# A change to a kernel

A Trainium2 kernel in Tile. Each change is traced through the code before it is run; then its result is given, and at the end why.

## The inputs

The reference program's inputs, by name, type and shape:

~~~text
x: float32 [384, 1024]
src: int32 [6528]
dst: int32 [6528]
edge_type_5: int32 [6528]
L0_gnn_edge_type_weights: float32 [4]
L0_gnn_wq: float32 [1024, 1024]
L0_gnn_bq: float32 [1024]
L0_gnn_wk: float32 [1024, 1024]
L0_gnn_bk: float32 [1024]
L0_gnn_wv: float32 [1024, 1024]
L0_gnn_bv: float32 [1024]
L0_gnn_wiq: float32 [1024, 1024]
L0_gnn_biq: float32 [1024]
L0_gnn_wik: float32 [1024, 1024]
L0_gnn_bik: float32 [1024]
L0_gnn_wiv: float32 [1024, 1024]
L0_gnn_biv: float32 [1024]
L0_gnn_wo: float32 [1024, 1024]
L0_gnn_bo: float32 [1024]
~~~

## The kernel

This version passes the check below. Parts that the changes do not touch are left out, as marked.

~~~python
from contextlib import ExitStack
import concourse.bass as bass
import concourse.tile as tile
from concourse import mybir
from concourse.masks import make_identity
from concourse._compat import with_exitstack
F32 = mybir.dt.float32
F32R = mybir.dt.float32r
I32 = mybir.dt.int32
F16 = mybir.dt.float16
PSC = 32768.0
BF16 = mybir.dt.bfloat16
AF = mybir.ActivationFunctionType
OP = mybir.AluOpType
AX = mybir.AxisListType
N, D, NT, KT, NP = 384, 1024, 3, 8, 8
E = 6528
EC = E // 128
CELLS = N * N
EPS = 1e-5
@with_exitstack
def gnn_kernel(ctx: ExitStack, tc: tile.TileContext, x, edges, erows, etw, wq, wk, wv, wiq, wik, wiv, wo,
               bcol, bo, out):
    nc = tc.nc
    const = ctx.enter_context(tc.tile_pool(name="const", bufs=1))
    big = ctx.enter_context(tc.tile_pool(name="big", bufs=1))
    wpool = ctx.enter_context(tc.tile_pool(name="wpool", bufs=4))
    work = ctx.enter_context(tc.tile_pool(name="work", bufs=2))
    psum = ctx.enter_context(tc.tile_pool(name="psum", bufs=2, space=bass.MemoryType.PSUM))
    dram = ctx.enter_context(tc.tile_pool(name="dram", bufs=1, space=bass.MemoryType.DRAM))
    ctx.enter_context(tc.manual_schedule())
    EB = 6
    WARM = (20, 6, 0)
    NTAB, RNG = 3, EC // 3
    JI = [0, 1, 3, 5, 8, 11, 14, RNG]
    DETECTS = (0, 3, 6, 2, 2, 2, 4, 4, 4, 2, 2, 2, 2, 2, 2, 2)
    ACT, DVE, POOL, SP = nc.scalar, nc.vector, nc.gpsimd, nc.sync
    def bank(tag):
        return psum.tile([128, 512], F32, tag=tag, name=tag, bufs={"g": 3, "a": 1, "s": 4}[tag])
    def home(tag, dtype=F32, n=KT * N):
        return big.tile([128, n], dtype, tag=tag, name=tag)
    chunks = [(n, m) for n in ("v", "q", "k") for m in range(8)]
    chunks += [("iv", j) for j in range(8)]
    for p in range(8):
        chunks += [("iq", p), ("ik", p)]
    chunks += [("o", k) for k in range(8)]
    NCH = len(chunks)
    W = {"v": wv, "q": wq, "k": wk, "iq": wiq, "ik": wik, "iv": wiv, "o": wo}
    units = [[0], [1], [2], [3], [4, 5], [6, 7]] + [[c, c + 1] for c in range(8, 32, 2)]
    unit_of = {c: i for i, u in enumerate(units) for c in u}
    WO = NCH - 8
    raw, whl = {}, {}
    def load(w):
        if w < NCH:
            n, m = chunks[w]
            raw[w] = wpool.tile([128, D], F32, tag="raw", name="raw", bufs=8)
            SP.dma_start(raw[w], W[n][m])
    cols = const.tile([128, 200], F32, name="cols")
    ncol = [0]
    def col(n=1):
        c = ncol[0]
        ncol[0] += n
        return cols[:, c:c + n]
    l1 = const.tile([128, 56], F32, name="l1")
    l1h = l1.bitcast(BF16).rearrange("p (c two) -> p c two", two=2)[:, :, 1]
    t_u, u_u, e_u, pw = col(18), col(18), col(18), col(4)
    u_g = {n: col() for n in ("iq", "ik", "o")}
    t_g = {n: col() for n in ("iq", "ik", "o")}
    def wscale(w):
        n = chunks[w][0]
        if n in u_g:
            return u_g[n]
        return u_u[:, unit_of[w]:unit_of[w] + 1]
    def planes_of(w):
        t = wpool.tile([128, 2, D], F16, tag="whl", name="whl", bufs=8)
        whl[w] = t[:, 0, :], t[:, 1, :]
    def hi(w, eng=None, c=slice(0, D)):
        if w < NCH:
            if w not in whl:
                planes_of(w)
            if eng is None:
                ACT.activation(whl[w][0][:, c], raw[w][:, c], AF.Copy, scale=wscale(w))
            else:
                eng.tensor_scalar(whl[w][0][:, c], raw[w][:, c], wscale(w), None, op0=OP.mult)
    def lo(w, eng=None, c=slice(0, D)):
        if w < NCH:
            (eng or DVE).scalar_tensor_tensor(whl[w][1][:, c], raw[w][:, c], wscale(w), whl[w][0][:, c],
                                              op0=OP.mult, op1=OP.subtract)
    def own_sum(c):
        planes_of(c)
        ACT.activation(whl[c][1].bitcast(BF16), raw[c], AF.Abs, accum_out=l1[:, c:c + 1])
    def pow2(dst, src, floor):
        DVE.tensor_scalar(dst.bitcast(I32), src.bitcast(I32), 0x7F800000, None, op0=OP.bitwise_and)
        DVE.tensor_scalar(dst, dst, floor, 2.0 ** -14, op0=OP.max, op1=OP.mult)
    def bound_mm(i):
        ps = bank("a" if i < 2 else "s")
        for j, c in enumerate(units[i]):
            nc.tensor.matmul(ps[:, 0:1], ones.to_broadcast([128, 128]), l1h[:, c:c + 1],
                             start=(j == 0), stop=(j == len(units[i]) - 1))
        return ps
    def bound_scale(i, ps):
        t, u, e = (a[:, i:i + 1] for a in (t_u, u_u, e_u))
        pow2(t, ps[:, 0:1], 1.0e-30)
        DVE.reciprocal(u, t)
        DVE.tensor_scalar(e, t, 2.0 ** -10, None, op0=OP.mult)
    scans = [(n, m) for n in ("iq", "ik", "o") for m in range(8)]
    sbuf = {}
    def scan_load(i):
        if 0 <= i < 24:
            n, m = scans[i]
            sbuf[i] = wpool.tile([128, D], F32, tag="scan", name="scan", bufs=3)
            SP.dma_start(sbuf[i], W[n][m])
    def scan_sum(i):
        if 0 <= i < 24:
            t = sbuf.pop(i)
            ACT.activation(t, t, AF.Abs, accum_out=l1[:, 32 + i:33 + i])
    xall = home("F", n=NT * D)
    xt = [xall[:, t * D:(t + 1) * D] for t in range(NT)]
    xna = home("D", n=NT * D)
    xn = [xna[:, t * D:(t + 1) * D] for t in range(NT)]
    ert = work.tile([128, N], F32, tag="e", name="er", bufs=EB)
    er = ert[:, :2 * EC].bitcast(I32)
    bc = const.tile([128, 48], F32, name="bc")
    ew = const.tile([128, 4], F32, name="ew")
    ed = const.tile([128, 3 * EC], I32, name="ed")
    SP.dma_start(ew, etw.partition_broadcast(128))
    for t in range(NT):
        if t == 2:
            load(0)
        SP.dma_start(xt[t], x[t * 128:(t + 1) * 128, :])
    SP.dma_start(er, erows)
    load(1)
    SP.dma_start(ed, edges)
    SP.dma_start(bc, bcol)
    for c in range(2, 7):
        load(c)
    ident = const.tile([128, 128], F32, name="ident")
    make_identity(nc, ident)
    upper = const.tile([128, 128], F32, name="upper")
    epsc, sq, dump, onec = (col() for _ in range(4))
    w8 = col(12)
    ones = onec.bitcast(BF16)[:, 0:1]
    EPSC = 2.0 ** -22
    DVE.memset(epsc, EPS * EPSC)
    ACT.activation(sq, epsc, AF.Exp)
    edge = const.tile([128, 4, EC], F32, name="edge")
# ... lines 147 to 149 left out
    tabs = [dram.tile([CELLS + 128, 1], F32, name=f"tab{g}") for g in range(NTAB)]
    ma = const.tile([128, NT, N], F32, name="ma")
    krow = dram.tile([EC, 128], F32, name="krow")
    zero = work.tile([128, N], F32, tag="e", name="zero", bufs=EB)
# ... lines 154 to 157 left out
        POOL.affine_select(upper, upper, pattern=[[1, 128]], compare_op=OP.is_gt, fill=0.0, base=0,
                           channel_multiplier=-1)
        POOL.iota(dump.bitcast(I32), pattern=[[0, 1]], base=CELLS, channel_multiplier=1)
        POOL.tensor_copy(w8[:, 8:9], dump.bitcast(I32))
        POOL.memset(zero, 0.0)
    def mask_fill():
        POOL.memset(ma, -3.0e38)
        for j in range(NT):
            POOL.tensor_scalar(ma[:, j, j * 128:(j + 1) * 128], ident, 3.0e38, -3.0e38, op0=OP.mult, op1=OP.add)
    def table_clear(g):
        SP.dma_start(tabs[g][:CELLS, :].rearrange("(j p m) o -> p j (m o)", p=128, m=N),
                     zero[:, None, :].to_broadcast([128, NT, N]))
    def mask_keys():
        POOL.tensor_copy(ed.bitcast(F32), ed)
        POOL.tensor_scalar(tmpe[:, 0, :], tmpe[:, 0, :], float(N), None, op0=OP.mult)
        POOL.tensor_tensor(key, tmpe[:, 0, :], tmpe[:, 1, :], OP.add)
    def softplus_a():
        DVE.tensor_scalar(w8[:, 0:4], ew, 0.0, None, op0=OP.max)
        DVE.scalar_tensor_tensor(w8[:, 4:8], ew, -1.0, ew, op0=OP.mult, op1=OP.min)
    def softplus_b():
        ACT.activation(w8[:, 4:8], w8[:, 4:8], AF.Exp)
        ACT.activation(w8[:, 4:8], w8[:, 4:8], AF.Ln, bias=1.0)
        ACT.activation(sq, epsc, AF.Sqrt)
    def softplus_c():
        DVE.tensor_tensor(w8[:, 4:8], w8[:, 4:8], w8[:, 0:4], OP.add)
        DVE.tensor_scalar(w8[:, 4:8], w8[:, 4:8], 8.0, 1.0e-37, op0=OP.mult, op1=OP.max)
# ... lines 184 to 189 left out
    krt = work.tile([128, N], F32, tag="e", name="kr", bufs=EB)
    kf = ert[:, :2 * EC]
    def key_rows():
        POOL.tensor_copy(kf, er)
        POOL.tensor_scalar(kf[:, :EC], kf[:, :EC], float(N), None, op0=OP.mult)
        POOL.tensor_tensor(krt[:, :EC], kf[:, :EC], kf[:, EC:], OP.add)
        SP.dma_start(krow.rearrange("c j -> (c j)").rearrange("(p e) -> p e", p=128), krt[:, :EC])
    rows = {}
    PA = 6
    sc_order = [r * RNG + j for j in range(RNG) for r in range(NTAB)]
    def parts(g):
        return [(r * RNG + g * PA, min(r * RNG + (g + 1) * PA, (r + 1) * RNG)) for r in range(NTAB)]
    krv = {}
    def key_load(g, s):
        if s == 0:
            krv[g] = work.tile([128, 2 * NT * N], F32, tag="pt", name="rows")
        c0, c1 = parts(g)[s]
# ... lines 207 to 210 left out
    def mask_base():
        for j in range(NT):
            d = work.tile([128, N], F32, tag="e", name="d", bufs=EB)
# ... lines 214 to 216 left out
    def mask_detect(c):
        jk = work.tile([128, 128], BF16, tag="junk", name="junk", bufs=2)
        DVE.scalar_tensor_tensor(jk, rows[c], key[:, c:c + 1], upper,
                                 op0=OP.is_equal, op1=OP.mult, accum_out=cnt[:, c:c + 1])
    def mask_index(j0, j1):
        k, n, i, t0 = (a.rearrange("p (r j) -> p r j", r=NTAB)[:, :, j0:j1] for a in (key, cnt, idx, tmpe[:, 0, :]))
        DVE.scalar_tensor_tensor(t0, n, 2.0 * CELLS, k, op0=OP.mult, op1=OP.add)
        DVE.tensor_scalar(i, t0, w8[:, 8:9], None, op0=OP.min)
# ... lines 225 to 238 left out
    def mask_load(g):
        assert nsc[0] == EC
        if g % 2 == 0:
            mbt["t"] = work.tile([128, 2, NT, N], F32, tag="pt", name="mbs")
        mbt[g] = mbt["t"][:, g % 2, :, :]
        POOL.dma_start(mbt[g], tabs[g][:CELLS, :].rearrange("(j p m) o -> p j (m o)", p=128, m=N))
    def mask_select(g):
        DVE.copy_predicated(ma, mbt[g].bitcast(I32), mbt[g])
    hT = home("A", F16, 2 * KT * N).rearrange("p (a k n) -> p a k n", a=2, k=KT)
    lnt = work.tile([128, N], F32, tag="e", name="lnt", bufs=EB)
    lps = {}
    def lcol(t, i, n=1):
        return lnt[:, 24 * t + i:24 * t + i + n]
    def ln_bn(t, h):
        DVE.bn_stats(lnt[:, 80 + 12 * t + 6 * h:86 + 12 * t + 6 * h], xt[t][:, h * 512:(h + 1) * 512])
    def ln_aggr(t):
        DVE.bn_aggr(lcol(t, 0, 2), lnt[:, 80 + 12 * t:92 + 12 * t].rearrange("p (a b) -> p a b", a=2))
        ACT.activation(lcol(t, 2), lcol(t, 1), AF.Sqrt, bias=epsc, scale=EPSC)
        POOL.tensor_scalar(lcol(t, 3), lcol(t, 1), EPSC, EPS * EPSC, op0=OP.mult, op1=OP.add)
    def ln_rstd(t):
        root, vq, inv, rstd = (lcol(t, i) for i in (2, 3, 4, 5))
        DVE.reciprocal(inv, root)
        DVE.scalar_tensor_tensor(root, vq, inv, root, op0=OP.mult, op1=OP.add)
        DVE.reciprocal(rstd, root)
        DVE.tensor_scalar(lcol(t, 6), lcol(t, 0), rstd, -1.0, op0=OP.mult, op1=OP.mult)
    def ln_norm(t, c0, c1, eng):
        src, dst = xt[t][:, c0:c1], xn[t][:, c0:c1]
        if eng is ACT:
            ACT.activation(dst, src, AF.Identity, bias=lcol(t, 6), scale=lcol(t, 5))
        else:
            eng.tensor_scalar(dst, src, lcol(t, 0), lcol(t, 5), op0=OP.subtract, op1=OP.mult)
    def ln_sub(t, c0, c1):
        POOL.tensor_tensor(xn[t][:, c0:c1], xt[t][:, c0:c1], lcol(t, 0).to_broadcast([128, c1 - c0]), OP.subtract)
    def ln_mul(t, c0, c1):
        POOL.tensor_tensor(xn[t][:, c0:c1], xn[t][:, c0:c1], lcol(t, 5).to_broadcast([128, c1 - c0]), OP.mult)
    def ln_turn(t, half):
        ps = lps[t, half] = bank("s" if t < 2 else "g")
# ... lines 276 to 278 left out
    def hblk(t, half, s):
        return hT[:, s, half * 4:half * 4 + 4, t * 128:(t + 1) * 128]
    def ln_hi(t, half, eng=ACT):
        ps = lps[t, half].rearrange("p (k n) -> p k n", k=4)
        if eng is ACT:
            ACT.activation(hblk(t, half, 0), ps, AF.Relu)
        else:
            eng.tensor_scalar(hblk(t, half, 0), ps, 0.0, None, op0=OP.max)
    def ln_lo(t, half):
        DVE.scalar_tensor_tensor(hblk(t, half, 1), lps[t, half].rearrange("p (k n) -> p k n", k=4), 0.0,
                                 hblk(t, half, 0), op0=OP.max, op1=OP.subtract)
    def warm(n):
        for i in range(n):
            ps = bank("g")
            nc.tensor.transpose(ps[:, :128], ident, ident)
# ... lines 294 to 327 left out
    lo(0, c=slice(0, 512))
# ... lines 329 to 331 left out
    lo(0, c=slice(512, D))
# ... lines 333 to 336 left out
    mask_keys()
    def mm3(ps, lhi, llo, rhi, rlo, first, last):
        nc.tensor.matmul(ps, lhi, rhi, start=first, stop=False)
        nc.tensor.matmul(ps, lhi, rlo, start=False, stop=False)
        nc.tensor.matmul(ps, llo, rhi, start=False, stop=last)
    def colmm(ps, w, src, k):
        h, l = whl[w]
        mm3(ps[:, :N], h[:, k * 128:(k + 1) * 128], l[:, k * 128:(k + 1) * 128],
            src[:, 0, k, :], src[:, 1, k, :], k == 0, k == KT - 1)
    def first_group(ps):
        def part(a, b, n0, n1):
            for k in range(KT):
                nc.tensor.matmul(ps[:, n0:n1], whl[0][a][:, k * 128:(k + 1) * 128], hT[:, b, k, n0:n1],
                                 start=(a == b == k == 0), stop=(a == 0 and b == 1 and k == KT - 1))
# ... lines 351 to 355 left out
        for t in range(2):
            for h in range(2):
                ln_lo(t, h)
        part(1, 0, 0, 256)
        own_sum(1)
        slot_pe(0, 2)
        part(0, 1, 0, 256)
        part(0, 0, 256, N)
        hi(1)
        lo(1)
        for h in range(2):
            ln_lo(2, h)
        part(1, 0, 256, N)
        slot_pe(0, 5)
        part(0, 1, 256, N)
    vkF = home("B").rearrange("p (k n) -> p k n", k=KT)
    vT = home("C", F16, 2 * KT * N).rearrange("p (a k n) -> p a k n", a=2, k=KT)
    qT = home("E", F16, 2 * KT * N).rearrange("p (a k n) -> p a k n", a=2, k=KT)
    fl = {"v": vkF, "k": vkF}
    pl = {"v": vT, "q": qT}
    BI = {"q": 0, "k": 1, "v": 2, "iq": 3, "ik": 4, "iv": 5}
    amax = {n: col(8) for n in "vqk"}
    top = {n: col() for n in "vqk"}
    t_x, u_x, B_x, a_x = ({n: col() for n in "vqk"} for _ in range(4))
    bsum = col(3)
    smx8 = col(8)
    ba = {"q": col(8), "k": col(8)}
    t_A, u_A, t_out, nscale, cc, smx = (col() for _ in range(6))
    sA, bA = col(8), col(8)
    def bias(n):
        return bc[:, BI[n] * 8:BI[n] * 8 + 8]
    def evict(n, m, w, ps):
        ACT.activation(fl[n][:, m, :], ps[:, :N], AF.Identity, bias=bias(n)[:, m:m + 1],
                       scale=e_u[:, unit_of[w]:unit_of[w] + 1])
    def absmax(n, m):
        (DVE if (n, m) in AMX else POOL).tensor_reduce(amax[n][:, m:m + 1], fl[n][:, m, :], axis=AX.X, op=OP.max, apply_absolute_value=True)
    AMX = {(n, m) for n in "vqk" for m in range(8)}
    def x_top(n):
        DVE.tensor_reduce(top[n], amax[n], axis=AX.X, op=OP.max)
    def x_turn(n):
        ps = bank("s")
        nc.tensor.transpose(ps[:, :128], top[n].to_broadcast([128, 128]), ident)
        return ps
    def x_scale(n, ps):
        DVE.tensor_reduce(top[n], ps[:, :128], axis=AX.X, op=OP.max)
        pow2(t_x[n], top[n], 1.0e-3)
        DVE.reciprocal(u_x[n], t_x[n])
    def x_hi(n, k):
        DVE.tensor_scalar(pl[n][:, 0, k, :], fl[n][:, k, :], u_x[n], None, op0=OP.mult)
    def x_lo(n, k):
        DVE.scalar_tensor_tensor(pl[n][:, 1, k, :], fl[n][:, k, :], u_x[n], pl[n][:, 0, k, :],
                                 op0=OP.mult, op1=OP.subtract)
    def bias_sums():
        for i, n in enumerate(("iq", "ik", "iv")):
            ACT.activation(smx8, bias(n), AF.Abs, accum_out=bsum[:, i:i + 1])
    def bias_mm():
        ps = bank("s")
        nc.tensor.matmul(ps[:, 0:3], ones.to_broadcast([128, 128]),
                         bsum.bitcast(BF16).rearrange("p (c two) -> p c two", two=2)[:, :, 1], start=True, stop=True)
        DVE.tensor_copy(bsum, ps[:, 0:3])
    def g_mm(n):
        i = 32 + 8 * ("iq", "ik", "o").index(n)
        ps = bank("s")
        nc.tensor.matmul(ps[:, 0:8], ones.to_broadcast([128, 128]), l1h[:, i:i + 8], start=True, stop=True)
        return ps
    def g_scale(n, ps):
        DVE.tensor_reduce(smx, ps[:, 0:8], axis=AX.X, op=OP.max)
        if n != "o":
            i = "qk".index(n[1])
            DVE.tensor_scalar(B_x[n[1]], u_x[n[1]], 2.0 ** -15, None, op0=OP.mult)
            DVE.scalar_tensor_tensor(smx, bsum[:, i:i + 1], B_x[n[1]], smx, op0=OP.mult, op1=OP.add)
        pow2(t_g[n], smx, 1.0e-30 if n == "o" else 1.0e-3)
        DVE.reciprocal(u_g[n], t_g[n])
        if n != "o":
            DVE.scalar_tensor_tensor(a_x[n[1]], u_x[n[1]], 2.0 ** -15, u_g[n], op0=OP.mult, op1=OP.mult)
            DVE.tensor_scalar(ba[n[1]], bias(n), a_x[n[1]], None, op0=OP.mult)
    def common_scale():
        DVE.tensor_tensor(cc, a_x["q"], a_x["k"], OP.mult)
        DVE.reciprocal(nscale, cc)
        DVE.tensor_scalar(nscale, nscale, -0.125, None, op0=OP.mult)
    def mask_scale(j):
        DVE.tensor_scalar(ma[:, j, :], ma[:, j, :], cc, -3.0e38, op0=OP.mult, op1=OP.max)
    U0 = unit_of[24]
    bob = {}
    def ao_scale():
        DVE.tensor_reduce(smx, t_u[:, U0:U0 + 4], axis=AX.X, op=OP.max)
        DVE.tensor_scalar(smx, smx, t_x["v"], 2.0 ** 30, op0=OP.mult, op1=OP.mult)
        DVE.tensor_tensor(smx, smx, bsum[:, 2:3], OP.add)
        pow2(t_A, smx, 1.0e-30)
        DVE.reciprocal(u_A, t_A)
        DVE.tensor_scalar(pw[:, 0:1], u_A, t_x["v"], None, op0=OP.mult)
        for i in range(2):
            DVE.tensor_scalar(sA[:, i:8:2], t_u[:, U0:U0 + 4], pw[:, 0:1], None, op0=OP.mult)
        DVE.tensor_scalar(bA, bias("iv"), u_A, None, op0=OP.mult)
    def out_scale():
        DVE.tensor_tensor(t_out, t_A, t_g["o"], OP.mult)
    own_at = {0: [2], 1: [3, 4], 2: [5, 6], 3: [7, 8], 4: [9]}
    hi_at = {1: [2], 2: [3], 3: [4, 5], 4: [6], 5: [7]}
    bnd_at = {(0, 2): 1, (0, 5): 2, (1, 5): 3, (2, 5): 4, (3, 5): 5, (5, 5): 6}
    for c in range(10, 32):
        own_at[c - 5] = [c]
    for c in range(8, 34):
        hi_at[c - 2] = [c]
    for i in range(7, len(units)):
        bnd_at[units[i][0] - 3, 5] = i
    SCAN0 = 8
    pend, post = [], []
    def flush(q):
        while q:
            q.pop(0)()
    def slot_head(w):
        flush(pend)
        for c in hi_at.get(w, []):
            hi(c)
        for c in own_at.get(w, []):
            own_sum(c)
        scan_sum(w - SCAN0)
        for c in hi_at.get(w, []):
            lo(c)
        flush(post)
        load(w + 7)
        scan_load(w - SCAN0 + 3)
    def slot_mid(w, k):
        if (w, k) in bnd_at:
            bound_scale(bnd_at[w, k], bound_mm(bnd_at[w, k]))
    X_AT = {9: "v", 17: "q", 25: "k"}
    PL_AT = {}
    for i in range(8):
        PL_AT.setdefault(11 + i, []).append(("v", i))
        for n, s in (("q", 19), ("k", 27)):
            PL_AT.setdefault(s + (0, 1, 2, 2, 3, 3, 4, 4)[i], []).append((n, i))
    def slot_extra(w):
        if w in X_AT:
            x_top(X_AT[w])
        for n, k in PL_AT.get(w, []):
            x_hi(n, k)
            x_lo(n, k)
        if w == 0:
            mask_values()
        if w == 12:
            ACT.activation(sq, epsc, AF.Exp)
        if w < NTAB:
            table_clear(w)
        if 3 <= w < 6:
            key_load(1, w - 3)
        if 9 <= w < 12:
            key_load(2, w - 9)
        if w == 13:
            mask_fill()
        if w == 16:
            mask_base()
        if w == 6:
            bias_sums()
        if w < 24:
            detects(DETECTS[w] if w < 16 else 2)
        if w >= 3:
            scatters(2)
        if w >= 29:
            mask_load(w - 29)
        if w == 29:
            bob["b"] = wpool.tile([128, D], F32, tag="scan", name="scan", bufs=3)
            SP.dma_start(bob["b"], bo.partition_broadcast(128))
        if w >= 31:
            for t in range(NT):
                POOL.tensor_tensor(xt[t], xt[t], bob["b"], OP.add)
    def slot_pe(w, k):
        slot_mid(w, k)
        if w == 7 and k == 3:
            bias_mm()
        if k == 1 and w - 1 in X_AT:
            x_scale(X_AT[w - 1], x_turn(X_AT[w - 1]))
        if k == 5 and w == 18:
            ps = g_mm("iq")
            post.append(lambda: g_scale("iq", ps))
        if k == 5 and w == 26:
            ps = g_mm("ik")
            post.append(lambda: g_scale("ik", ps))
            post.append(common_scale)
        if k == 5 and w == 28:
            post.append(ao_scale)
    w = 0
    for n in ("v", "q", "k"):
        if n == "q":
            fl["q"] = home("D").rearrange("p (k n) -> p k n", k=KT)
        for m in range(8):
            slot_head(w)
            slot_extra(w)
            ps = bank("g")
            if w == 0:
                first_group(ps)
            else:
                for k in range(KT):
                    colmm(ps, w, hT, k)
                    slot_pe(w, k)
            pend.append(lambda n=n, m=m, w=w, ps=ps: (evict(n, m, w, ps), absmax(n, m)))
            w += 1
    pl["k"] = home("A", F16, 2 * KT * N).rearrange("p (a k n) -> p a k n", a=2, k=KT)
    vhl = home("D", F16, NT * 2 * NP * 2 * 64).rearrange("p (t h s d) -> p t h s d", t=NT, h=2 * NP, s=2)
    def v2_evict(u, t, ps):
        a = ps[:, :256].rearrange("p (a b) -> p a b", a=4)
        h, l = (vhl[:, t, 4 * u:4 * u + 4, s, :] for s in range(2))
        ACT.activation(h, a, AF.Copy, scale=2.0 ** -15)
        DVE.scalar_tensor_tensor(l, a, 2.0 ** -15, h, op0=OP.mult, op1=OP.subtract)
    for u in range(4):
        for t in range(NT):
            ps = bank("g")
            for k in range(KT):
                if (t, k) in ((0, 0), (1, 4)):
                    slot_head(w + t)
                    slot_extra(w + t)
                h, l = (a[:, k % 4 * 256:k % 4 * 256 + 256] for a in whl[w + k // 4])
                mm3(ps[:, :256], vT[:, 0, k, t * 128:(t + 1) * 128], vT[:, 1, k, t * 128:(t + 1) * 128], h, l,
                    k == 0, k == KT - 1)
                if t != 1:
                    slot_pe(w + t // 2, k)
            pend.append(lambda u=u, t=t, ps=ps: v2_evict(u, t, ps))
            if t == 1:
                flush(pend)
        w += 2
    kT = pl["k"]
    aoT = home("B", F16, 2 * KT * N).rearrange("p (a k n) -> p a k n", a=2, k=KT)
    qk2 = {}
    gps = {}
    tasks, early = [], pend
    now = [-1]
    W0 = w
    def qk_evict(w):
        n, p = chunks[w]
        g = n[1]
        f = work.tile([128, N], F32, tag="f", name="f", bufs=2)
        ACT.activation(f, gps.pop(w)[:, :N], AF.Identity, bias=ba[g][:, p:p + 1], scale=2.0 ** -15)
        t = qk2[g, p] = work.tile([128, 2, N], F16, tag=g + "2", name=g + "2", bufs=3)
        DVE.tensor_copy(t[:, 0, :], f)
        DVE.tensor_tensor(t[:, 1, :], f, t[:, 0, :], OP.subtract)
    LOPOOL = ()
    def qk_head(w):
        hi(w + 2)
        lo(w + 2, POOL if w + 2 in LOPOOL else None)
        load(w + 7)
    def fill_qk():
        nonlocal w
        for p in range(8):
            for n in ("iq", "ik"):
                tasks.append(lambda w=w: qk_head(w))
                if now[0] < 0:
                    flush(early)
                    flush(tasks)
                gps[w] = bank("g")
                for k in range(KT):
                    colmm(gps[w], w, qT if n == "iq" else kT, k)
                    if now[0] < 0:
                        more(w, k)
                    yield 3
                early.append(lambda w=w: qk_evict(w))
                w += 1
    def more(w, k):
        if k == 1 and w - W0 < 3:
            mask_select(w - W0)
        if k == 4 and w - W0 == 2:
            for j in range(NT):
                mask_scale(j)
        if k == 5 and w == W0 + 2:
            ps = g_mm("o")
            early.append(lambda: g_scale("o", ps))
            early.append(out_scale)
    OT = [(0, 0), (0, 1), (1, 0), (1, 1), (2, 0), (2, 1)]
    oacc = {}
    def omm(a, k, c=(0, 512)):
        t, h = OT[a]
        hh, ll = (z[:, h * 512 + c[0]:h * 512 + c[1]] for z in whl[WO + k])
        mm3(oacc[a][:, c[0]:c[1]], aoT[:, 0, k, t * 128:(t + 1) * 128], aoT[:, 1, k, t * 128:(t + 1) * 128],
            hh, ll, k == 0, k == KT - 1)
    def o_step(k):
        return 3 * k + 9
    def wo_head(k):
        hi(WO + k)
        lo(WO + k)
        load(WO + k + 5)
    def fill_o():
        for k in range(2, 8):
            tasks.append(lambda k=k: wo_head(k))
        for k in range(7):
            for a in range(3):
                while now[0] < o_step(k):
                    yield 0
                if k == 0:
                    oacc[a] = bank("g")
                omm(a, k)
                yield 4
    J = 24
    ma_t = [ma[:, t, :] for t in range(NT)]
    sps, es, sts, pls, avs, aof = {}, {}, {}, {}, {}, {}
    ptv = []
    def pt_setup():
        for _ in range(2):
            f = work.tile([128, 2 * NT * N], F32, tag="pt", name="pt").bitcast(F16)
            ptv.extend(f[:, j * 6 * N:(j + 1) * 6 * N].rearrange("p (c n) -> p c n", c=6) for j in range(2))
    def do_S(j):
        p, t = divmod(j, 3)
        q, k = qk2["q", p], qk2["k", p]
        sps[j] = [bank("s"), bank("s")]
        for i, (a, b) in enumerate(((0, 0), (0, 1), (1, 0))):
            for o in range(2):
                r = slice(o * 64, o * 64 + 64)
                nc.tensor.matmul(sps[j][o][:, :N], q[r, a, t * 128:(t + 1) * 128], k[r, b, :],
                                 start=(i == 0), stop=(i == 2))
    def do_ttr(j, o):
        if o == 0:
            sts[j] = work.tile([128, 8], F32, tag="st", name="st", bufs=5)
            es[j] = [work.tile([128, N], F32, tag="e", name="e", bufs=EB) for _ in range(2)]
        DVE.tensor_tensor_reduce(es[j][o], sps[j][o][:, :N], ma_t[j % 3], nscale, 3.0e38, OP.add, OP.min,
                                 sts[j][:, o:o + 1])
    def do_exp(j, o):
        s = sts[j]
        ACT.activation(es[j][o], es[j][o], AF.Exp, bias=s[:, o:o + 1], scale=-1.0, accum_out=s[:, 2 + o:3 + o])
    def do_norm(j):
        DVE.reciprocal(sts[j][:, 4:6], sts[j][:, 2:4])
        DVE.tensor_scalar(sts[j][:, 4:6], sts[j][:, 4:6], PSC, None, op0=OP.mult)
    def do_hi(j, o):
        if o == 0:
            pls[j] = [work.tile([128, 2, N], F16, tag="pp", name="pp", bufs=6) for _ in range(2)]
        ACT.activation(pls[j][o][:, 0, :], es[j][o], AF.Copy, scale=sts[j][:, 4 + o:5 + o])
    def do_lo(j, o):
        DVE.scalar_tensor_tensor(pls[j][o][:, 1, :], es[j][o], sts[j][:, 4 + o:5 + o], pls[j][o][:, 0, :],
                                 op0=OP.mult, op1=OP.subtract)
    def do_turn(j, o):
        p, t = divmod(j, 3)
        SP.dma_start_transpose(ptv[(2 * p + o) % 4][:, :, t * 128:(t + 1) * 128],
                               pls[j][o].rearrange("p a n -> p (a n)"))
    TERMS = ((0, 0), (1, 0), (0, 1))
    def do_av(p):
        ps = avs[p] = bank("a")
        for k in range(3):
            for j, (sv, sp) in enumerate(TERMS):
                for o in range(2):
                    h = 2 * p + o
                    nc.tensor.matmul(ps[o * 64:o * 64 + 64, :N], vhl[:, k, h, sv, :], ptv[h % 4][:, 3 * sp + k, :],
                                     start=(k == 0 and j == 0), stop=(k == 2 and j == 2))
    def do_ao(p):
        f = aof[p] = work.tile([128, N], F32, tag="aof", name="aof")
        ACT.activation(f, avs.pop(p)[:, :N], AF.Identity, scale=sA[:, p:p + 1], bias=bA[:, p:p + 1])
        ACT.activation(aoT[:, 0, p, :], f, AF.Copy)
        (DVE if p == 7 else POOL).tensor_tensor(aoT[:, 1, p, :], f, aoT[:, 0, p, :], OP.subtract)
    gens = [fill_qk(), fill_o()]
    credit = [0.0]
    def fill(n):
        credit[0] += n
        while credit[0] > 0 and gens:
            try:
                c = next(gens[0])
            except StopIteration:
                gens.pop(0)
                continue
            if c == 0:
                credit[0] = 0.0
                return
            credit[0] -= c
    PRE, RATE = 84, 16
    fill(PRE)
    pt_setup()
    AVLAG = 6
    for j in range(J + 4):
        now[0] = j
        if j < J:
            do_S(j)
        fill(RATE / 2)
        fill(RATE / 2)
        if 0 <= j - AVLAG and (j - AVLAG) % 3 == 0 and (j - AVLAG) // 3 < 8:
            do_av((j - AVLAG) // 3)
        flush(early)
        if 0 <= j - 1 < J:
            for o in range(2):
                do_hi(j - 1, o)
        if j < J:
            do_ttr(j, 0)
            do_ttr(j, 1)
        if 0 <= j - 1 < J:
            for o in range(2):
                do_lo(j - 1, o)
        if j < J:
            do_exp(j, 0)
            do_exp(j, 1)
            do_norm(j)
        if 0 <= j - AVLAG and (j - AVLAG) % 3 == 0 and (j - AVLAG) // 3 < 8:
            do_ao((j - AVLAG) // 3)
        if 0 <= j - 1 < J:
            for o in range(2):
                do_turn(j - 1, o)
        flush(tasks)
    while gens:
        now[0] = 999
        fill(999)
    def finish(a, c=(0, 512)):
        t, h = OT[a]
        y = xall[:, t * D + h * 512 + c[0]:t * D + h * 512 + c[1]]
        DVE.scalar_tensor_tensor(y, oacc[a][:, c[0]:c[1]], t_out, y, op0=OP.mult, op1=OP.add)
        SP.dma_start(out[t * 128:(t + 1) * 128, h * 512 + c[0]:h * 512 + c[1]], y)
    for a in range(3, 6):
        oacc[a] = bank("s")
        for k in range(7):
            omm(a, k)
    for a in range(6):
        omm(a, 7)
        finish(a)
def kernel(x, src, dst, edge_type_5, L0_gnn_edge_type_weights, L0_gnn_wq, L0_gnn_bq, L0_gnn_wk, L0_gnn_bk,
           L0_gnn_wv, L0_gnn_bv, L0_gnn_wiq, L0_gnn_biq, L0_gnn_wik, L0_gnn_bik, L0_gnn_wiv, L0_gnn_biv,
           L0_gnn_wo, L0_gnn_bo):
    import numpy as np
    import concourse.bacc as bacc
    from concourse.bass_utils import run_bass_kernel_spmd
    def rows(w):
        return np.ascontiguousarray(np.asarray(w).reshape(8, 128, 8, 128).transpose(0, 3, 2, 1)).reshape(8, 128, 1024)
    def cols(w):
        return np.ascontiguousarray(np.asarray(w).T).reshape(8, 128, 1024)
    def units(w):
        t = np.ascontiguousarray(np.asarray(w).T).reshape(2, 4, 128, 4, 256)
        return np.ascontiguousarray(t.transpose(3, 0, 2, 1, 4)).reshape(8, 128, 1024)
    ins = {
        "x": np.asarray(x),
        "edges": np.ascontiguousarray(np.concatenate(
            [np.asarray(a).reshape(EC, 128).T for a in (src, dst, edge_type_5)], axis=1)),
        "erows": np.ascontiguousarray(np.concatenate([np.asarray(a).reshape(128, EC) for a in (src, dst)], axis=1)),
        "etw": np.asarray(L0_gnn_edge_type_weights),
        "wq": rows(L0_gnn_wq), "wk": rows(L0_gnn_wk), "wv": rows(L0_gnn_wv),
        "wiq": rows(L0_gnn_wiq), "wik": rows(L0_gnn_wik),
        "wiv": units(L0_gnn_wiv), "wo": cols(L0_gnn_wo),
        "bcol": np.ascontiguousarray(np.concatenate(
            [np.asarray(b).reshape(8, 128).T for b in (L0_gnn_bq, L0_gnn_bk, L0_gnn_bv, L0_gnn_biq, L0_gnn_bik, L0_gnn_biv)],
            axis=1)),
        "bo": np.asarray(L0_gnn_bo),
    }
    nc = bacc.Bacc("TRN2", target_bir_lowering=False, num_devices=1)
    arrays, args = {}, []
    for name, a in ins.items():
        arrays[f"in_{name}_dram"] = a
        args.append(nc.dram_tensor(f"in_{name}_dram", a.shape, mybir.dt.from_np(a.dtype), kind="ExternalInput").ap())
    args.append(nc.dram_tensor("out_0_dram", (N, D), F32, kind="ExternalOutput").ap())
    with tile.TileContext(nc) as tc:
        gnn_kernel(tc, *args)
    r = run_bass_kernel_spmd(nc, [arrays], core_ids=[0])
    return r.results[0]["out_0_dram"]
~~~

## The check

Each version is built for the chip and then run in the instruction-level simulator with its race detector on. The run must end, and the outputs must be finite and agree with the reference within bounds. A version can fail by a data race, a semaphore race, a deadlock, NaN or inf, wrong values, a read of memory that it has not written, or a refusal by the build. The simulator fills memory that was never written with NaN and refuses most reads of bytes that still belong to an earlier tile. Tile gives a tile its slot at its first write; tiles of one tag take their slots in the order in which the code first writes them, while other ready work may be reordered; a deadlock over slots is found when the kernel is built.

## Change 1, to the kernel above

~~~diff
--- before.py
+++ after.py
@@ -46,7 +46,7 @@
     chunks += [("o", k) for k in range(8)]
     NCH = len(chunks)
     W = {"v": wv, "q": wq, "k": wk, "iq": wiq, "ik": wik, "iv": wiv, "o": wo}
-    units = [[0], [1], [2], [3], [4, 5], [6, 7]] + [[c, c + 1] for c in range(8, 32, 2)]
+    units = [[0], [1], [2], [3], [4, 5], [6, 7]] + [[c, c + 1] for c in (8, 10, 12, 14, 24, 26, 28, 30)]
     unit_of = {c: i for i, u in enumerate(units) for c in u}
     WO = NCH - 8
     raw, whl = {}, {}
@@ -61,11 +61,11 @@
         c = ncol[0]
         ncol[0] += n
         return cols[:, c:c + n]
-    l1 = const.tile([128, 56], F32, name="l1")
+    l1 = const.tile([128, 64], F32, name="l1")
     l1h = l1.bitcast(BF16).rearrange("p (c two) -> p c two", two=2)[:, :, 1]
     t_u, u_u, e_u, pw = col(18), col(18), col(18), col(4)
-    u_g = {n: col() for n in ("iq", "ik", "o")}
-    t_g = {n: col() for n in ("iq", "ik", "o")}
+    u_g = {n: col() for n in ("k", "iq", "ik", "o")}
+    t_g = {n: col() for n in ("k", "iq", "ik", "o")}
     def wscale(w):
         n = chunks[w][0]
         if n in u_g:
@@ -89,6 +89,7 @@
     def own_sum(c):
         planes_of(c)
         ACT.activation(whl[c][1].bitcast(BF16), raw[c], AF.Abs, accum_out=l1[:, c:c + 1])
+    SMALL = 2.0 ** -100
     def pow2(dst, src, floor):
         DVE.tensor_scalar(dst.bitcast(I32), src.bitcast(I32), 0x7F800000, None, op0=OP.bitwise_and)
         DVE.tensor_scalar(dst, dst, floor, 2.0 ** -14, op0=OP.max, op1=OP.mult)
@@ -100,18 +101,18 @@
         return ps
     def bound_scale(i, ps):
         t, u, e = (a[:, i:i + 1] for a in (t_u, u_u, e_u))
-        pow2(t, ps[:, 0:1], 1.0e-30)
+        pow2(t, ps[:, 0:1], SMALL)
         DVE.reciprocal(u, t)
         DVE.tensor_scalar(e, t, 2.0 ** -10, None, op0=OP.mult)
-    scans = [(n, m) for n in ("iq", "ik", "o") for m in range(8)]
+    scans = [(n, m) for n in ("k", "iq", "ik", "o") for m in range(8)]
     sbuf = {}
     def scan_load(i):
-        if 0 <= i < 24:
+        if 0 <= i < 32:
             n, m = scans[i]
             sbuf[i] = wpool.tile([128, D], F32, tag="scan", name="scan", bufs=3)
             SP.dma_start(sbuf[i], W[n][m])
     def scan_sum(i):
-        if 0 <= i < 24:
+        if 0 <= i < 32:
             t = sbuf.pop(i)
             ACT.activation(t, t, AF.Abs, accum_out=l1[:, 32 + i:33 + i])
     xall = home("F", n=NT * D)
@@ -371,25 +372,36 @@
     vkF = home("B").rearrange("p (k n) -> p k n", k=KT)
     vT = home("C", F16, 2 * KT * N).rearrange("p (a k n) -> p a k n", a=2, k=KT)
     qT = home("E", F16, 2 * KT * N).rearrange("p (a k n) -> p a k n", a=2, k=KT)
-    fl = {"v": vkF, "k": vkF}
+    fl = {"v": vkF}
     pl = {"v": vT, "q": qT}
     BI = {"q": 0, "k": 1, "v": 2, "iq": 3, "ik": 4, "iv": 5}
     amax = {n: col(8) for n in "vqk"}
     top = {n: col() for n in "vqk"}
-    t_x, u_x, B_x, a_x = ({n: col() for n in "vqk"} for _ in range(4))
-    bsum = col(3)
+    t_x, u_x = ({n: col() for n in "vqk"} for _ in range(2))
+    B_x, a_x = ({n: col() for n in ("k", "iq", "ik")} for _ in range(2))
+    bsum = col(4)
+    ksc = col()
     smx8 = col(8)
-    ba = {"q": col(8), "k": col(8)}
+    ba = {n: col(8) for n in ("k", "iq", "ik")}
     t_A, u_A, t_out, nscale, cc, smx = (col() for _ in range(6))
     sA, bA = col(8), col(8)
     def bias(n):
         return bc[:, BI[n] * 8:BI[n] * 8 + 8]
     def evict(n, m, w, ps):
-        ACT.activation(fl[n][:, m, :], ps[:, :N], AF.Identity, bias=bias(n)[:, m:m + 1],
-                       scale=e_u[:, unit_of[w]:unit_of[w] + 1])
-    def absmax(n, m):
-        (DVE if (n, m) in AMX else POOL).tensor_reduce(amax[n][:, m:m + 1], fl[n][:, m, :], axis=AX.X, op=OP.max, apply_absolute_value=True)
-    AMX = {(n, m) for n in "vqk" for m in range(8)}
+        if n == "k":
+            f = work.tile([128, N], F32, tag="f", name="f", bufs=2)
+            h, l = (kT[:, s, m, :] for s in range(2))
+            ACT.activation(f, ps[:, :N], AF.Identity, bias=ba[n][:, m:m + 1], scale=2.0 ** -15)
+        else:
+            f = fl[n][:, m, :]
+            ACT.activation(f, ps[:, :N], AF.Identity, bias=bias(n)[:, m:m + 1],
+                           scale=e_u[:, unit_of[w]:unit_of[w] + 1])
+        def rest():
+            if n == "k":
+                DVE.tensor_copy(h, f)
+                POOL.tensor_tensor(l, f, h, OP.subtract)
+            DVE.tensor_reduce(amax[n][:, m:m + 1], f, axis=AX.X, op=OP.max, apply_absolute_value=True)
+        post.append(rest)
     def x_top(n):
         DVE.tensor_reduce(top[n], amax[n], axis=AX.X, op=OP.max)
     def x_turn(n):
@@ -398,39 +410,45 @@
         return ps
     def x_scale(n, ps):
         DVE.tensor_reduce(top[n], ps[:, :128], axis=AX.X, op=OP.max)
-        pow2(t_x[n], top[n], 1.0e-3)
+        if n == "k":
+            DVE.tensor_scalar(top[n], top[n], t_g[n], 32.0, op0=OP.mult, op1=OP.mult)
+        pow2(t_x[n], top[n], 2.0 ** -10)
         DVE.reciprocal(u_x[n], t_x[n])
+        if n != "v":
+            DVE.tensor_scalar(B_x["i" + n], u_x[n], 2.0 ** -15, None, op0=OP.mult)
+        if n == "k":
+            DVE.tensor_scalar(ksc, B_x["ik"], t_g[n], 32.0, op0=OP.mult, op1=OP.mult)
     def x_hi(n, k):
         DVE.tensor_scalar(pl[n][:, 0, k, :], fl[n][:, k, :], u_x[n], None, op0=OP.mult)
     def x_lo(n, k):
         DVE.scalar_tensor_tensor(pl[n][:, 1, k, :], fl[n][:, k, :], u_x[n], pl[n][:, 0, k, :],
                                  op0=OP.mult, op1=OP.subtract)
     def bias_sums():
-        for i, n in enumerate(("iq", "ik", "iv")):
+        for i, n in enumerate(("k", "iq", "ik", "iv")):
             ACT.activation(smx8, bias(n), AF.Abs, accum_out=bsum[:, i:i + 1])
     def bias_mm():
         ps = bank("s")
-        nc.tensor.matmul(ps[:, 0:3], ones.to_broadcast([128, 128]),
+        nc.tensor.matmul(ps[:, 0:4], ones.to_broadcast([128, 128]),
                          bsum.bitcast(BF16).rearrange("p (c two) -> p c two", two=2)[:, :, 1], start=True, stop=True)
-        DVE.tensor_copy(bsum, ps[:, 0:3])
+        DVE.tensor_copy(bsum, ps[:, 0:4])
+        DVE.memset(B_x["k"], 1.0 / 32)
     def g_mm(n):
-        i = 32 + 8 * ("iq", "ik", "o").index(n)
-        ps = bank("s")
+        i = 32 + 8 * ("k", "iq", "ik", "o").index(n)
+        ps = bank("a" if n == "o" else "s")
         nc.tensor.matmul(ps[:, 0:8], ones.to_broadcast([128, 128]), l1h[:, i:i + 8], start=True, stop=True)
         return ps
     def g_scale(n, ps):
         DVE.tensor_reduce(smx, ps[:, 0:8], axis=AX.X, op=OP.max)
         if n != "o":
-            i = "qk".index(n[1])
-            DVE.tensor_scalar(B_x[n[1]], u_x[n[1]], 2.0 ** -15, None, op0=OP.mult)
-            DVE.scalar_tensor_tensor(smx, bsum[:, i:i + 1], B_x[n[1]], smx, op0=OP.mult, op1=OP.add)
-        pow2(t_g[n], smx, 1.0e-30 if n == "o" else 1.0e-3)
+            i = ("k", "iq", "ik").index(n)
+            DVE.scalar_tensor_tensor(smx, bsum[:, i:i + 1], B_x[n], smx, op0=OP.mult, op1=OP.add)
+        pow2(t_g[n], smx, SMALL if n == "o" else 2.0 ** -10)
         DVE.reciprocal(u_g[n], t_g[n])
         if n != "o":
-            DVE.scalar_tensor_tensor(a_x[n[1]], u_x[n[1]], 2.0 ** -15, u_g[n], op0=OP.mult, op1=OP.mult)
-            DVE.tensor_scalar(ba[n[1]], bias(n), a_x[n[1]], None, op0=OP.mult)
+            DVE.tensor_scalar(a_x[n], u_g[n], B_x[n], None, op0=OP.mult)
+            DVE.tensor_scalar(ba[n], bias(n), a_x[n], None, op0=OP.mult)
     def common_scale():
-        DVE.tensor_tensor(cc, a_x["q"], a_x["k"], OP.mult)
+        DVE.tensor_tensor(cc, a_x["iq"], a_x["ik"], OP.mult)
         DVE.reciprocal(nscale, cc)
         DVE.tensor_scalar(nscale, nscale, -0.125, None, op0=OP.mult)
     def mask_scale(j):
@@ -440,8 +458,8 @@
     def ao_scale():
         DVE.tensor_reduce(smx, t_u[:, U0:U0 + 4], axis=AX.X, op=OP.max)
         DVE.tensor_scalar(smx, smx, t_x["v"], 2.0 ** 30, op0=OP.mult, op1=OP.mult)
-        DVE.tensor_tensor(smx, smx, bsum[:, 2:3], OP.add)
-        pow2(t_A, smx, 1.0e-30)
+        DVE.tensor_tensor(smx, smx, bsum[:, 3:4], OP.add)
+        pow2(t_A, smx, SMALL)
         DVE.reciprocal(u_A, t_A)
         DVE.tensor_scalar(pw[:, 0:1], u_A, t_x["v"], None, op0=OP.mult)
         for i in range(2):
@@ -451,14 +469,23 @@
         DVE.tensor_tensor(t_out, t_A, t_g["o"], OP.mult)
     own_at = {0: [2], 1: [3, 4], 2: [5, 6], 3: [7, 8], 4: [9]}
     hi_at = {1: [2], 2: [3], 3: [4, 5], 4: [6], 5: [7]}
-    bnd_at = {(0, 2): 1, (0, 5): 2, (1, 5): 3, (2, 5): 4, (3, 5): 5, (5, 5): 6}
-    for c in range(10, 32):
+    bnd_at = {(0, 2): 1, (0, 5): 2, (1, 5): 3, (2, 5): 4, (3, 5): 5, (5, 2): 6}
+    for c in range(10, 16):
         own_at[c - 5] = [c]
+    for c in range(24, 32):
+        own_at[c - 6] = [c]
     for c in range(8, 34):
         hi_at[c - 2] = [c]
     for i in range(7, len(units)):
-        bnd_at[units[i][0] - 3, 5] = i
-    SCAN0 = 8
+        c = units[i][0]
+        bnd_at[(c - 3, 2) if c < 16 else (c - 4, 5)] = i
+    SCAN0 = 5
+    X_AT = {9: "v", 17: "q", 25: "k"}
+    PL_AT = {}
+    for i in range(8):
+        PL_AT[11 + i] = [("v", i)]
+        PL_AT.setdefault((19, 20, 22, 23, 25, 26, 28, 29)[i], []).append(("q", i))
+    G_AT = {(13, 2): "k", (21, 5): "iq", (29, 5): "ik"}
     pend, post = [], []
     def flush(q):
         while q:
@@ -466,7 +493,7 @@
     def slot_head(w):
         flush(pend)
         for c in hi_at.get(w, []):
-            hi(c)
+            hi(c, DVE if c % 3 == 1 and 3 < c < 34 else None)
         for c in own_at.get(w, []):
             own_sum(c)
         scan_sum(w - SCAN0)
@@ -478,12 +505,6 @@
     def slot_mid(w, k):
         if (w, k) in bnd_at:
             bound_scale(bnd_at[w, k], bound_mm(bnd_at[w, k]))
-    X_AT = {9: "v", 17: "q", 25: "k"}
-    PL_AT = {}
-    for i in range(8):
-        PL_AT.setdefault(11 + i, []).append(("v", i))
-        for n, s in (("q", 19), ("k", 27)):
-            PL_AT.setdefault(s + (0, 1, 2, 2, 3, 3, 4, 4)[i], []).append((n, i))
     def slot_extra(w):
         if w in X_AT:
             x_top(X_AT[w])
@@ -522,21 +543,20 @@
         slot_mid(w, k)
         if w == 7 and k == 3:
             bias_mm()
-        if k == 1 and w - 1 in X_AT:
+        if k == 5 and w - 1 in X_AT:
             x_scale(X_AT[w - 1], x_turn(X_AT[w - 1]))
-        if k == 5 and w == 18:
-            ps = g_mm("iq")
-            post.append(lambda: g_scale("iq", ps))
-        if k == 5 and w == 26:
-            ps = g_mm("ik")
-            post.append(lambda: g_scale("ik", ps))
-            post.append(common_scale)
+        if (w, k) in G_AT:
+            g_scale(G_AT[w, k], g_mm(G_AT[w, k]))
+            if G_AT[w, k] == "ik":
+                common_scale()
         if k == 5 and w == 28:
             post.append(ao_scale)
     w = 0
     for n in ("v", "q", "k"):
         if n == "q":
             fl["q"] = home("D").rearrange("p (k n) -> p k n", k=KT)
+        if n == "k":
+            kT = home("B", F16, 2 * KT * N).rearrange("p (a k n) -> p a k n", a=2, k=KT)
         for m in range(8):
             slot_head(w)
             slot_extra(w)
@@ -547,10 +567,9 @@
                 for k in range(KT):
                     colmm(ps, w, hT, k)
                     slot_pe(w, k)
-            pend.append(lambda n=n, m=m, w=w, ps=ps: (evict(n, m, w, ps), absmax(n, m)))
+            pend.append(lambda n=n, m=m, w=w, ps=ps: evict(n, m, w, ps))
             w += 1
-    pl["k"] = home("A", F16, 2 * KT * N).rearrange("p (a k n) -> p a k n", a=2, k=KT)
-    vhl = home("D", F16, NT * 2 * NP * 2 * 64).rearrange("p (t h s d) -> p t h s d", t=NT, h=2 * NP, s=2)
+    vhl = home("A", F16, NT * 2 * NP * 2 * 64).rearrange("p (t h s d) -> p t h s d", t=NT, h=2 * NP, s=2)
     def v2_evict(u, t, ps):
         a = ps[:, :256].rearrange("p (a b) -> p a b", a=4)
         h, l = (vhl[:, t, 4 * u:4 * u + 4, s, :] for s in range(2))
@@ -572,8 +591,7 @@
             if t == 1:
                 flush(pend)
         w += 2
-    kT = pl["k"]
-    aoT = home("B", F16, 2 * KT * N).rearrange("p (a k n) -> p a k n", a=2, k=KT)
+    aoT = home("D", F16, 2 * KT * N).rearrange("p (a k n) -> p a k n", a=2, k=KT)
     qk2 = {}
     gps = {}
     tasks, early = [], pend
@@ -583,15 +601,21 @@
         n, p = chunks[w]
         g = n[1]
         f = work.tile([128, N], F32, tag="f", name="f", bufs=2)
-        ACT.activation(f, gps.pop(w)[:, :N], AF.Identity, bias=ba[g][:, p:p + 1], scale=2.0 ** -15)
+        ACT.activation(f, gps.pop(w)[:, :N], AF.Identity, bias=ba[n][:, p:p + 1],
+                       scale=2.0 ** -15 if g == "q" else ksc)
         t = qk2[g, p] = work.tile([128, 2, N], F16, tag=g + "2", name=g + "2", bufs=3)
-        DVE.tensor_copy(t[:, 0, :], f)
-        DVE.tensor_tensor(t[:, 1, :], f, t[:, 0, :], OP.subtract)
+        def planes():
+            DVE.tensor_copy(t[:, 0, :], f)
+            DVE.tensor_tensor(t[:, 1, :], f, t[:, 0, :], OP.subtract)
+        later.append(planes)
     LOPOOL = ()
+    later, soon = [], []
     def qk_head(w):
-        hi(w + 2)
-        lo(w + 2, POOL if w + 2 in LOPOOL else None)
-        load(w + 7)
+        scan_sum(w - SCAN0)
+        scan_load(w - SCAN0 + 3)
+        for c in {W0: [w + 2], W0 + 1: [w + 2, w + 3]}.get(w, [w + 3]):
+            hi(c)
+            (soon if now[0] >= 0 else later).append(lambda c=c: (lo(c), load(c + 5)))
     def fill_qk():
         nonlocal w
         for p in range(8):
@@ -600,11 +624,15 @@
                 if now[0] < 0:
                     flush(early)
                     flush(tasks)
+                    flush(later)
                 gps[w] = bank("g")
                 for k in range(KT):
                     colmm(gps[w], w, qT if n == "iq" else kT, k)
                     if now[0] < 0:
                         more(w, k)
+                    if (w, k) == (W0 + 5, 5):
+                        ps = g_mm("o")
+                        early.append(lambda ps=ps: (g_scale("o", ps), out_scale()))
                     yield 3
                 early.append(lambda w=w: qk_evict(w))
                 w += 1
@@ -614,10 +642,6 @@
         if k == 4 and w - W0 == 2:
             for j in range(NT):
                 mask_scale(j)
-        if k == 5 and w == W0 + 2:
-            ps = g_mm("o")
-            early.append(lambda: g_scale("o", ps))
-            early.append(out_scale)
     OT = [(0, 0), (0, 1), (1, 0), (1, 1), (2, 0), (2, 1)]
     oacc = {}
     def omm(a, k, c=(0, 512)):
@@ -626,22 +650,25 @@
         mm3(oacc[a][:, c[0]:c[1]], aoT[:, 0, k, t * 128:(t + 1) * 128], aoT[:, 1, k, t * 128:(t + 1) * 128],
             hh, ll, k == 0, k == KT - 1)
     def o_step(k):
-        return 3 * k + 9
+        return 3 * k + 8
+    wready = [0, 0, 0] + [99] * 5
     def wo_head(k):
         hi(WO + k)
-        lo(WO + k)
-        load(WO + k + 5)
+        soon.append(lambda: (lo(WO + k), load(WO + k + 5)))
+        wready[k] = now[0] + 2
     def fill_o():
-        for k in range(2, 8):
-            tasks.append(lambda k=k: wo_head(k))
-        for k in range(7):
-            for a in range(3):
-                while now[0] < o_step(k):
-                    yield 0
-                if k == 0:
-                    oacc[a] = bank("g")
-                omm(a, k)
-                yield 4
+        todo = [(a, k) for k in range(6) for a in range(3)]
+        todo += [(a, k) for k in range(6) for a in range(3, 6)] + [(a, 6) for a in range(6)]
+        while todo:
+            a, k = todo[0]
+            if now[0] < max(o_step(k), wready[k], J + 1 if a > 2 else 0):
+                yield 0
+                continue
+            todo.pop(0)
+            if k == 0:
+                oacc[a] = bank("g" if a < 3 else "s")
+            omm(a, k)
+            yield 4
     J = 24
     ma_t = [ma[:, t, :] for t in range(NT)]
     sps, es, sts, pls, avs, aof = {}, {}, {}, {}, {}, {}
@@ -671,13 +698,22 @@
     def do_norm(j):
         DVE.reciprocal(sts[j][:, 4:6], sts[j][:, 2:4])
         DVE.tensor_scalar(sts[j][:, 4:6], sts[j][:, 4:6], PSC, None, op0=OP.mult)
+        for o in PO:
+            POOL.tensor_tensor(es[j][o], es[j][o], sts[j][:, 4 + o:5 + o].to_broadcast([128, N]), OP.mult)
     def do_hi(j, o):
         if o == 0:
             pls[j] = [work.tile([128, 2, N], F16, tag="pp", name="pp", bufs=6) for _ in range(2)]
-        ACT.activation(pls[j][o][:, 0, :], es[j][o], AF.Copy, scale=sts[j][:, 4 + o:5 + o])
+        if o in PO:
+            DVE.tensor_copy(pls[j][o][:, 0, :], es[j][o])
+        else:
+            ACT.activation(pls[j][o][:, 0, :], es[j][o], AF.Copy, scale=sts[j][:, 4 + o:5 + o])
+    PO = (1,)
     def do_lo(j, o):
-        DVE.scalar_tensor_tensor(pls[j][o][:, 1, :], es[j][o], sts[j][:, 4 + o:5 + o], pls[j][o][:, 0, :],
-                                 op0=OP.mult, op1=OP.subtract)
+        if o in PO:
+            POOL.tensor_tensor(pls[j][o][:, 1, :], es[j][o], pls[j][o][:, 0, :], OP.subtract)
+        else:
+            DVE.scalar_tensor_tensor(pls[j][o][:, 1, :], es[j][o], sts[j][:, 4 + o:5 + o], pls[j][o][:, 0, :],
+                                     op0=OP.mult, op1=OP.subtract)
     def do_turn(j, o):
         p, t = divmod(j, 3)
         SP.dma_start_transpose(ptv[(2 * p + o) % 4][:, :, t * 128:(t + 1) * 128],
@@ -714,34 +750,37 @@
     fill(PRE)
     pt_setup()
     AVLAG = 6
-    for j in range(J + 4):
+    WSTEPS = {18: 3, 19: 4, 20: 5, 22: 6, 23: 7}
+    for j in range(J + 8):
         now[0] = j
         if j < J:
             do_S(j)
         fill(RATE / 2)
-        fill(RATE / 2)
         if 0 <= j - AVLAG and (j - AVLAG) % 3 == 0 and (j - AVLAG) // 3 < 8:
             do_av((j - AVLAG) // 3)
+        fill(RATE / 2)
+        if 0 <= j - 1 < J:
+            do_hi(j - 1, 0)
         flush(early)
+        if j < J:
+            for o in range(2):
+                do_ttr(j, o)
+                do_exp(j, o)
         if 0 <= j - 1 < J:
-            for o in range(2):
-                do_hi(j - 1, o)
-        if j < J:
-            do_ttr(j, 0)
-            do_ttr(j, 1)
-        if 0 <= j - 1 < J:
+            do_hi(j - 1, 1)
             for o in range(2):
                 do_lo(j - 1, o)
-        if j < J:
-            do_exp(j, 0)
-            do_exp(j, 1)
-            do_norm(j)
+                do_turn(j - 1, o)
+        flush(later)
         if 0 <= j - AVLAG and (j - AVLAG) % 3 == 0 and (j - AVLAG) // 3 < 8:
             do_ao((j - AVLAG) // 3)
-        if 0 <= j - 1 < J:
-            for o in range(2):
-                do_turn(j - 1, o)
+        if j < J:
+            do_norm(j)
         flush(tasks)
+        if j in WSTEPS:
+            wo_head(WSTEPS[j])
+        later.extend(soon)
+        soon.clear()
     while gens:
         now[0] = 999
         fill(999)
@@ -750,10 +789,6 @@
         y = xall[:, t * D + h * 512 + c[0]:t * D + h * 512 + c[1]]
         DVE.scalar_tensor_tensor(y, oacc[a][:, c[0]:c[1]], t_out, y, op0=OP.mult, op1=OP.add)
         SP.dma_start(out[t * 128:(t + 1) * 128, h * 512 + c[0]:h * 512 + c[1]], y)
-    for a in range(3, 6):
-        oacc[a] = bank("s")
-        for k in range(7):
-            omm(a, k)
     for a in range(6):
         omm(a, 7)
         finish(a)
~~~

### Trace

1. Diff, in order.
   - `units` drops chunks 16–23, leaving 14 units. `l1` grows to 64 columns. `u_g`/`t_g` gain "k".
   - `pow2` floors become powers of two. `scans` grows to 32.
   - `fl` loses "k". `evict` for "k" writes an "f" tile and later `kT`, with `rest` queued on `post`. `x_scale`, `g_scale` and `bias_mm` are rekeyed.
   - `own_at`, `bnd_at`, `SCAN0`, `PL_AT` and `G_AT` are retimed, and some `hi` go to DVE.
   - Homes: `kT` goes to tag "B", `vhl` to "A", `aoT` to "D".
   - `qk_evict`, `qk_head` and `wo_head` are rescheduled through `later`/`soon`, and `fill_o` through `todo` and `wready`.
   - Attention: head half o=1 is normalised on POOL, and the loop runs J+8 steps.

2. Do the scan sums precede their readers? `scan_sum(w - 5)` gives "k" sums 0–7 at slots 5–12, and `g_mm("k")` is at (13,2). "iq" sums 8–15 run at slots 13–20, read at (21,5). "ik" sums 16–23 run at 21–28, read at (29,5). "o" sums 24–31 reach slot 36 through `qk_head`. `fill(84)` makes 28 trips of 3, ending at w=35, k=3. Step j=0 makes six more trips and its `flush(tasks)` runs `qk_head(36)`, hence sum 31. `(W0 + 5, 5)` falls in j=3. Every read column is written earlier; the last column is 32+31=63, inside 64.

3. Scale columns. `B_x["k"]` is memset in `bias_mm` at (7,3), before (13,2). `B_x["iq"]` is written by `x_scale("q")` at (18,5), and "ik" and `ksc` at (26,5). Both are before use, and (26,5) and (29,5) are called in the iv loop by t=0 and t=2. `cols` adds up to 58+8+4+12+24+3+6+6+4+1+8+24+6+16=180 of 200. `ba["k"]` is ready before `evict` at slot 17.

4. Bounds. `own_sum(10)`/`own_sum(11)` run at slots 5/6, bound at (7,2), `hi(10)` at slot 8. `own_sum(30)`/`own_sum(31)` run at 24/25, bound at (26,5), `hi(30)` at 28. Raw chunk 24 is loaded at slot 17 and summed at 18. Correct order.

5. Tag "whl", 8 slots. The first-write order now mixes: 20, 24, 21, 25, 22, 26, 23, 27, 28, 29. At slot 23 the live tiles are 23–29, seven of them; at slot 24, 24–30. Slots come from a free pool, so eight suffice.

6. Homes. `vhl` in "A" replaces `hT`, whose last read is `colmm` at w=23. The first `v2_evict` comes in a later flush, during the iv slots. `aoT` in "D" replaces `fl["q"]`, whose last read is `x_lo("q", 7)` at slot 29, and the first `do_ao` is in the attention loop. Both follow their predecessor's last reader.

7. `kT` in "B" replaces `vkF`, with `bufs=1`. Is the last reader of `vkF` before the first write of `kT`? Chunk 16 is the first "k" chunk. Its `evict` is popped from `pend` in `slot_head(17)`. There it writes `f` and appends `rest`. `flush(post)` of the same head runs `DVE.tensor_copy(h, f)` with `h = kT[:, 0, 0, :]`, the first write of `kT`.

8. The readers of `vkF`: `PL_AT[11 + i] = [("v", i)]` places plane 6 at slot 17 and plane 7 at slot 18. `slot_extra(17)` follows `slot_head(17)` and issues `x_hi("v", 6)` and `x_lo("v", 6)`, reading `fl["v"][:, 6, :]`. `slot_extra(18)` does the same for 7. Four DVE reads of `vkF` therefore come after the first write of its successor.

9. Was this order harmless before? Previously "k" used the same `vkF` tile, so writing row 0 at slot 17 conflicted only with row 0, read at slot 11. Rows 6 and 7 were rewritten at slots 23 and 24. Now the whole tile changes owner, so row-wise reasoning no longer applies.

10. What happens: `kT` receives its slot at the `tensor_copy`, which needs `vkF` released, and the release depends on all its accessors, including the planes of slots 17 and 18. All four are DVE instructions written after the copy. With the written order kept, a copy that waits holds the reads behind it: copy waits for release, release waits for reads, reads wait behind copy. No other engine performs those reads.

11. Can the reads move ahead? They depend only on `vkF`, `u_x["v"]` and `vT`, all available, so free reordering could lift them over the blocked copy. The kernel enters `tc.manual_schedule()`, whose name indicates that the written order per engine is kept. The chance of a reordering remains the main doubt.

12. Remaining places.
    - Raw slots: `load(c+5)` in the deferred lambda follows `lo(c)`, and the reused raw chunk c-3 was consumed earlier.
    - `q2`/`k2`: chunks 36 and 37 are evicted by j=3 and first read at j=6.
    - `wo_head`: the planes of 3–7 take over from chunks 43–47, which finish by about j=18, before their reuse.
    - `lo` runs in the step after, and `wready` is now+2.
    - PSUM: `oacc` 3–5 take "s" from now ≥ 25, after `do_S(23)`. `g_mm("o")` uses "a" at j=3, read the same step, before `do_av(0)` at j=6.
    - POOL operands in `do_norm` and `do_lo` are SBUF tiles, so its lack of a PSUM port is not touched.

13. Weighing: the other retimings close by slot numbers. The single-slot tag "B" does not: its new tile is first written at slot 17, while the old one is still read on the same in-order engine at slots 17 and 18. With the written order kept, that is a cycle the build should find. The forecast is a slot deadlock, with a reordering scheduler as the remaining way to a pass.

Verdict before the run: it deadlocks (chance of passing: 30 in 100).

### Result

The version deadlocked.

~~~text
DeadlockException: Deadlock detected!
Tile B_1169 (needed by I-1234, InstTensorCopy from kernel.py::401) is waiting for a slot of tag 'B' (without tag= or offset=, a tile's tag is its name) of pool 'big' (bufs=1); all of that tag's slots are held by B_267.
Tile scan_1351 (needed by I-1352, InstDMACopy from kernel.py::113) is waiting for a slot of tag 'scan' (without tag= or offset=, a tile's tag is its name) of pool 'wpool' (bufs=3); all of that tag's slots are held by scan_1178, scan_1239, scan_1292.
If the tiles on a line above must be live at the same time, raise bufs= for their tag or give some of them another tag.
  line 828, in kernel: with tile.TileContext(nc) as tc:
~~~

## Trying a fix

Steps 7 to 10 found this fault: B_267 is `vkF`, B_1169 is `kT`, and I-1234 is `DVE.tensor_copy(h, f)` of slot 17, ahead of the "v" planes of slots 17 and 18. The scan line follows: at slot 19 the `evict` of chunk 18 holds ACT before `scan_sum`.

~~~diff
--- before.py
+++ after.py
@@ -484,5 +484,5 @@
     PL_AT = {}
     for i in range(8):
-        PL_AT[11 + i] = [("v", i)]
+        PL_AT.setdefault((11, 12, 13, 13, 14, 15, 15, 16)[i], []).append(("v", i))
         PL_AT.setdefault((19, 20, 22, 23, 25, 26, 28, 29)[i], []).append(("q", i))
     G_AT = {(13, 2): "k", (21, 5): "iq", (29, 5): "ik"}
~~~

All eight "v" planes are now written by `slot_extra(16)`, before `flush(post)` of slot 17 first writes `kT`; `x_scale("v")` at (10, 5) still precedes them. Homes "A" and "D" already follow their last readers. The scan tag is tight at slot 29, where `bob` joins three live tiles, but its waits end with the sums of slots 30 and 31. A second fault hidden behind this one, or in left-out lines, is the remaining risk; a pass is likely. Chance of passing: 80 in 100.

The patched version passed the check.

The run confirms the patch; it was not run on a chip. Both deadlock lines are gone, so the "scan" wait was a consequence. The patch cures the fault for the check, adds no dependency, and gives up one "v" plane per slot: slots 13 and 15 take two. The forecast's "its waits end with the sums of slots 30 and 31" misses one: `scan_load(29)` at slot 31 waits for the sum in `qk_head(32)` or for `bob`'s release. No other place needs mending.

## Why change 1 failed

The rule: with `bufs=1`, the first write of a new tile of a tag waits until every use of the old one has finished, so no use of the old tile may stand behind that write, either later on the same engine or on another engine behind an instruction that waits for it. It comes from slots being given at the first write and from `tc.manual_schedule()`. Before the change "k" was evicted row by row into `vkF` itself, so no second tile of tag "B" was first written until `aoT`, after every read of `vkF`.

On a chip. The build stops while the instructions are being ordered, so no program exists and nothing reaches a chip.

The trace in hindsight. The forecast of a deadlock was right, and steps 7, 8 and 10 decided it. Step 11 rested on a guess from the name `tc.manual_schedule()`; the result settles it, since the reads were not lifted over the copy. The patched version passed, which bears out the other homes and slot numbers of the trace for the check. The counts of step 2 hold: 28 trips of 3 cover chunks 32, 33, 34 and k=0 to 3 of chunk 35. RATE 16 in two halves of 8 then gives three trips and three more at j=0, ending at chunk 36, k=1, so `qk_head(36)` runs at j=0.

To carry over. When a change replaces reuse of one tile by a new tile of the same `bufs=1` tag, list every use of the old tile and check that, under manual scheduling, none is written after the new tile's first write on the same engine, and none on another engine stands behind an instruction that waits for that write.
